# A change to a kernel

A Trainium2 kernel in raw Bass. Each change is traced through the code before it is run; then its result is given, and at the end why.

## The inputs

The reference program's inputs, by name, type and shape:

~~~text
x: float32 [32, 64, 256]
ctx_512: float32 [32, 64, 64]
L0_attn_q_w: float32 [256, 256]
L0_attn_q_b: float32 [256]
L0_attn_k_w: float32 [256, 256]
L0_attn_k_b: float32 [256]
L0_attn_v_w: float32 [256, 256]
L0_attn_v_b: float32 [256]
L0_attn_o_w: float32 [256, 256]
L0_attn_o_b: float32 [256]
L0_xattn_q_norm_w: float32 [256]
L0_xattn_k_norm_w: float32 [64]
L0_xattn_w_out: float32 [256, 256]
L0_ffn_Wq: float32 [256, 256]
L0_ffn_Wk: float32 [256, 256]
L0_ffn_Wv: float32 [256, 256]
L0_ffn_Wo: float32 [256, 256]
L0_ffn_w_ln1: float32 [256]
L0_ffn_w_ln2: float32 [256]
L0_ffn_Wr: float32 [8, 256]
L0_ffn_Wg: float32 [8, 512, 256]
L0_ffn_Wu: float32 [8, 512, 256]
L0_ffn_Wd: float32 [8, 256, 512]
L1_attn_w_qkv: float32 [384, 256]
L1_attn_b_qkv: float32 [384]
L1_attn_w_out: float32 [256, 256]
L1_attn_b_out: float32 [256]
L1_xattn_Wq: float32 [2048, 256]
L1_xattn_w_kc_q: float32 [16, 128, 192]
L1_xattn_w_kc_kv: float32 [16, 128, 64]
L1_xattn_W_qr: float32 [16, 192, 64]
L1_xattn_W_kr: float32 [16, 64, 64]
L1_xattn_Wo: float32 [256, 2048]
L1_ffn_weight_up: float32 [1024, 256]
L1_ffn_weight_down: float32 [256, 1024]
L1_ffn_norm_weight: float32 [256]
L1_ffn_gamma: float32 [256]
~~~

## The kernel

This version passes the check below. Parts that the changes do not touch are left out, as marked.

~~~python
from collections import namedtuple
from contextlib import ExitStack
import numpy as np
import concourse.bass as bass
from concourse import mybir
ALU = mybir.AluOpType
ACT = mybir.ActivationFunctionType
AX = mybir.AxisListType
F32 = mybir.dt.float32
BF16 = mybir.dt.bfloat16
F32R = mybir.dt.float32r
U32 = mybir.dt.uint32
# ... lines 13 to 15 left out
PAIRS = B // 2
# ... lines 17 to 42 left out
FFN = [("up", KC * HID), ("down", HID // P * D)]
EXPERT = [("gate", KC * I), ("up", KC * I), ("down", I // P * D)]
# ... lines 45 to 78 left out
def pipelined(eng, groups, per, stages, margin=2):
    deepest = max(lag for _, lag in stages)
    first = min(groups, -(-(deepest + margin) // per))
    for unit in range(first * per):
        for stage, lag in stages:
            if unit >= lag:
                stage((unit - lag) // per, (unit - lag) % per)
    if first < groups:
        with eng.Fori(first, groups) as i:
            for u in range(per):
                for stage, lag in stages:
                    stage(i + (u - lag) // per, (u - lag) % per)
    for unit in range(groups * per, groups * per + deepest):
        for stage, lag in stages:
            if unit - lag < groups * per:
                stage((unit - lag) // per, (unit - lag) % per)
# ... lines 95 to 102 left out
def decoder(nc, dram, out):
    with ExitStack() as ctx:
# ... lines 105 to 134 left out
        T, SM = part(tables, TABLES), part(small, SMALL)
# ... lines 136 to 154 left out
        ld = sems("ld", "x0 xt0 early0 x xt ctx tables causal small early l1a latent ffn expert0 expert1")
# ... lines 156 to 158 left out
        def stat_cols(slot, j, n=1):
            return stat[:, slot * 64 + j:slot * 64 + j + n]
        def dve_add_residual(L, i, slot, unit, pair, acc, out_ready, acc_times=1):
# ... lines 162 to 167 left out
            nc.vector.tensor_tensor(xn[:, slot], acc, X[:, pair, :], ALU.add).then_inc(L.s.y.sem, 1)
        def dve_norm_stats(L, unit, slot):
# ... lines 170 to 175 left out
            nc.vector.tensor_scalar(stat_cols(slot, 10), stat_cols(slot, 9), LN_EPS, None, ALU.add).then_inc(L.s.eps.sem, 1)
# ... lines 177 to 179 left out
        def dve_norm(L, unit, slot):
            wait_done(nc.vector, L.s.rstd, unit)
            nc.vector.tensor_scalar(xn[:, slot], xn[:, slot], stat_cols(slot, 8), stat_cols(slot, 11),
                                    ALU.subtract, ALU.mult).then_inc(L.s.xn.sem, 1)
        def pool_store_x(L, unit, slot, pair):
            wait_done(nc.gpsimd, L.s.xn if L.norm else L.s.y, unit)
            if L.twice:
                nc.gpsimd.tensor_tensor(X[:, pair, :], X[:, pair, :], xn[:, slot], ALU.add).then_inc(L.s.x_stored.sem, 1)
            else:
                nc.gpsimd.tensor_copy(X[:, pair, :], xn[:, slot]).then_inc(L.s.x_stored.sem, 1)
        def act_square(L, unit, slot):
            wait_done(nc.scalar, L.s.xn if L.norm else L.s.y, unit)
            wait_freed(nc.scalar, L.s.xtr if L.transposes else L.s.xo, unit, 2)
            nc.scalar.activation(xo[:, slot], xn[:, slot], ACT.Square, accum_out=stat_cols(slot, 12)).then_inc(L.s.ss.sem, 1)
        def dve_mean_square(L, unit, slot):
            wait_done(nc.vector, L.s.ss, unit)
            nc.vector.tensor_scalar(stat_cols(slot, 13), stat_cols(slot, 12), 1.0 / D, L.rms, ALU.mult,
                                    ALU.add).then_inc(L.s.ms.sem, 1)
        def pool_rms(L, unit, slot):
            wait_done(nc.gpsimd, L.s.ms, unit)
            nc.gpsimd.tensor_tensor(stat_cols(slot, 14), stat_cols(slot, 13), T.negsq, ALU.pow).then_inc(L.s.rr.sem, 1)
# ... lines 201 to 205 left out
            wait_freed(nc.tensor, L.s.xe, unit, 1)
            if L.v_ahead is not None:
                nc.tensor.wait_ge(L.s.vbd.sem, L.s.vbd.base + least(unit + 1 + L.v_ahead, PAIRS))
            if L.router:
                wait_freed(nc.tensor, L.s.lg, unit, 1)
            src = xo if L.rms else xn
            for kc in range(KC):
                mm = nc.tensor.transpose(ps[:, 5, kc * P:(kc + 1) * P], src[:, slot, kc * P:(kc + 1) * P], T.ident)
            mm.then_inc(L.s.xtr.sem, 1)
        def act_copy_xt(L, unit, slot):
            wait_done(nc.scalar, L.s.xtr, unit)
            if L.router:
                wait_freed(nc.scalar, L.s.xt_stored, unit, 2)
                wait_freed(nc.scalar, L.s.routed, unit, 2)
            for kc in range(KC):
                scale = L.xt_scale[:, kc:kc + 1] if L.xt_scale is not None else 1.0
                dst = xe[:, slot, kc, :] if L.router else XT[:, kc, bass.ds(unit * P, P)]
                a = nc.scalar.activation(dst, ps[:, 5, kc * P:(kc + 1) * P], ACT.Copy, scale=scale)
            a.then_inc(L.s.xe.sem, 1)
        def pool_store_xt(L, unit, slot, pair):
            wait_done(nc.gpsimd, L.s.xe, unit)
            high = x_parts[:, 0, :, bass.ds(pair * P, P)]
            nc.gpsimd.tensor_copy(high, xe[:, slot]).then_inc(L.s.x_high.sem, 1)
            wait_done(nc.gpsimd, L.s.x_high, unit)
            nc.gpsimd.tensor_tensor(x_parts[:, 1, :, bass.ds(pair * P, P)], xe[:, slot], high.bitcast(F32),
                                    ALU.subtract).then_inc(L.s.xt_stored.sem, 1)
        def wait_sublayer(eng, L):
            eng.wait_ge(L.s.x_stored.sem, L.s.x_stored.base + PAIRS)
            if L.router:
                wait_done(eng, L.s.lg, PAIRS - 1)
            if L.transposes:
                wait_done(eng, L.s.xt_stored if L.router else L.s.xe, PAIRS - 1)
            elif L.rms:
                wait_done(eng, L.s.xo, PAIRS - 1)
        lin = named(bias_x=True, norm=True, rms=1e-5, transposes=False, router=False, xt_scale=None, twice=False,
                              s=sems("lin", POST + " ready xts q_psum kv_psum qb kb vb low ex qk kvz kvz_masked att "
                                     "den rden an atr anT o xb vones"))
        qk = wk.kbd[:, 0:1024].rearrange("p (b n) -> p b n", b=2)
        qk_exp = wk.pT.rearrange("p (b n) -> p b n", b=2)
        v_one = wk.sd[:, 0:544].rearrange("p (b h n) -> p b h n", b=2, h=2)
        kvz = wk.sd[:, 544:1632].rearrange("p (b q n) -> p b q n", b=2, q=4)
        an = wk.qT.rearrange("p (b n) -> p b n", b=2)
        lin_rec = scores_inv
        def lin_pool():
            s = lin.s
            pool = nc.gpsimd
            pool.memset(v_one[:, :, :, 128:136], 1.0).then_inc(s.vones.sem, 1)
            cross_keys_pool()
            pool.wait_ge(ld.xt0.sem, ld.xt0.base + 16)
            pool.wait_ge(ld.x0.sem, ld.x0.base + 16)
            pool.wait_ge(ld.small.sem, ld.small.base + 16)
            pool.wait_ge(ld.tables.sem, ld.tables.base + 16)
            def load(i, k):
                u = 2 * i + k
                if isinstance(u, int) and u == FIRST:
                    pool.wait_ge(ld.xt.sem, ld.xt.base + 16)
                    pool.wait_ge(ld.x.sem, ld.x.base + 16)
                wait_freed(pool, s.kv_psum, u, 2)
                pool.tensor_copy(xts[:, k], XT[:, :, bass.ds(u * P, P)]).then_inc(s.xts.sem, 1)
# ... lines 265 to 273 stand in the diff
            pe.wait_ge(ld.early0.sem, ld.early0.base + 16)
            pe.wait_ge(ld.tables.sem, ld.tables.base + 16)
            def project(i, k):
                u = 2 * i + k
                wait_done(pe, s.xts, u)
                wait_freed(pe, s.qb, u, 2)
                for m in range(2):
                    for kc in range(KC):
                        mm = pe.matmul(ps[:, 2 + k, m * P:(m + 1) * P], early.l0_q[:, kc * D + m * P:kc * D + (m + 1) * P],
                                       xts[:, k, kc], start=kc == 0, stop=kc == 1)
                mm.then_inc(s.q_psum.sem, 1)
                wait_freed(pe, s.kb, u, 2)
                wait_freed(pe, s.vb, u, 2)
                for kc in range(KC):
                    mm = pe.matmul(ps[:, k, :], xts[:, k, kc], early.l0_kv[:, kc * 512:(kc + 1) * 512],
                                   start=kc == 0, stop=kc == 1)
                mm.then_inc(s.kv_psum.sem, 1)
            def sums(i, k):
                u = 2 * i + k
                wait_done(pe, s.qk, u)
                wait_done(pe, s.vb, u)
                pe.wait_ge(s.vones.sem, s.vones.base + 1)
                wait_freed(pe, s.kvz_masked, u, 1)
                for b in range(2):
                    for h in range(2):
                        r = slice(64 * b, 64 * b + 64)
                        mm = pe.matmul(ps[:, 4 + b, h * 136:(h + 1) * 136], qk[r, k, 256 + h * P:256 + (h + 1) * P],
                                       v_one[r, k, h, :], start=True, stop=True)
                mm.then_inc(s.kvz.sem, 1)
            def attend(i, k):
                u = 2 * i + k
                wait_done(pe, s.kvz_masked, u)
                wait_freed(pe, s.an, u, 1)
                for b in range(2):
                    for h in range(2):
                        mm = pe.matmul(ps[64 * b:64 * b + 64, 6, h * 136:(h + 1) * 136],
                                       qk[:, k, h * P + 64 * b:h * P + 64 * b + 64], kvz[:, k, 2 * b + h, :],
                                       start=True, stop=True)
                mm.then_inc(s.att.sem, 1)
            def turn(i, k):
                u = 2 * i + k
                wait_done(pe, s.an, u)
                wait_freed(pe, s.y, u, 1)
                for h in range(2):
                    mm = pe.transpose(ps[:, 7, 256 + h * P:256 + (h + 1) * P], an[:, k, h * P:(h + 1) * P], T.ident)
                mm.then_inc(s.atr.sem, 1)
            def project_out(i, k):
                u = 2 * i + k
                wait_done(pe, s.anT, u)
                wait_freed(pe, s.y, u, 1)
                for h in range(2):
                    mm = pe.matmul(ps[:, 7, 0:D], avT[:, k, h], early.l0_o[:, h * D:(h + 1) * D], start=h == 0, stop=h == 1)
                mm.then_inc(s.o.sem, 1)
            pipelined(pe, PAIRS // 2, 2, [(attend, 2), (project, 0), (sums, 1), (project_out, 3), (turn, 2)])
        def lin_act():
            s = lin.s
            act = nc.scalar
            act.wait_ge(ld.small.sem, ld.small.base + 16)
            act.wait_ge(ld.tables.sem, ld.tables.base + 16)
            act.activation(ident_bf[:, :], T.ident, ACT.Copy).then_inc(setup.ident.sem, 1)
            def bias_q(i, k):
                u = 2 * i + k
                wait_done(act, s.q_psum, u)
                wait_freed(act, s.att, u, 2)
                for m in range(2):
                    a = act.activation(qk[:, k, m * P:(m + 1) * P], ps[:, 2 + k, m * P:(m + 1) * P], ACT.Identity,
                                       bias=SM.l0_qb[:, m:m + 1])
                a.then_inc(s.qb.sem, 1)
            def exponent(i, k):
                u = 2 * i + k
                wait_done(act, s.low, u)
                act.activation(qk_exp[:, k], qk_exp[:, k], ACT.Exp).then_inc(s.ex.sem, 1)
            def copy_att(i, k):
                u = 2 * i + k
# ... lines 348 to 355 stand in the diff
            dve.wait_ge(ld.small.sem, ld.small.base + 16)
            dve.wait_ge(ld.tables.sem, ld.tables.base + 16)
            def bias_kv(i, k):
                u = 2 * i + k
                wait_done(dve, s.kv_psum, u)
                wait_freed(dve, s.kvz, u, 2)
                dve.tensor_tensor(qk[:, k, 256:512], ps[:, k, 0:256], SM.l0_kvb[:, 0:256], ALU.add).then_inc(s.kb.sem, 1)
                dve.tensor_tensor(v_one[:, k, :, 0:P], ps[:, k, 256:512].rearrange("p (h n) -> p h n", h=2),
                                  SM.l0_kvb[:, 256:512].rearrange("p (h n) -> p h n", h=2), ALU.add).then_inc(s.vb.sem, 1)
            def low(i, k):
                u = 2 * i + k
                wait_done(dve, s.qb, u)
                wait_done(dve, s.kb, u)
                wait_freed(dve, s.qk, u, 2)
                dve.tensor_scalar(qk_exp[:, k], qk[:, k], 0.0, None, ALU.min).then_inc(s.low.sem, 1)
            def elu(i, k):
                u = 2 * i + k
                wait_done(dve, s.ex, u)
                dve.scalar_tensor_tensor(out=qk[:, k], in0=qk[:, k], scalar=0.0, in1=qk_exp[:, k], op0=ALU.max,
                                         op1=ALU.add).then_inc(s.qk.sem, 1)
            def keep_heads(i, k):
                u = 2 * i + k
                wait_done(dve, s.kvz, u)
                wait_freed(dve, s.att, u, 2)
                mask = T.kvz_mask[:, None, :].broadcast_to([P, 2, 136])
                for b in range(2):
                    ins = dve.tensor_tensor(kvz[:, k, 2 * b:2 * b + 2, :], ps[:, 4 + b, 0:272].rearrange("p (h n) -> p h n", h=2),
                                            mask, ALU.mult)
                ins.then_inc(s.kvz_masked.sem, 1)
            def divide(i, k):
                u = 2 * i + k
                wait_done(dve, s.att, u)
                both = ps[:, 6, 0:272].rearrange("p (h n) -> p h n", h=2)
                den = scores_sum[:, k, :]
                dve.tensor_scalar(den.rearrange("p (h n) -> p h n", h=2), both[:, :, 128:136], 1e-6, None,
                                  ALU.add).then_inc(s.den.sem, 1)
                wait_done(dve, s.den, u)
                dve.reciprocal(lin_rec[:, k, :], den).then_inc(s.rden.sem, 1)
                wait_done(dve, s.rden, u)
                wait_freed(dve, s.atr, u, 2)
                for h in range(2):
                    rec = lin_rec[:, k, 8 * h:8 * h + 8, None].broadcast_to([P, 8, 16])
                    ins = dve.tensor_tensor(an[:, k, h * P:(h + 1) * P].rearrange("p (n e) -> p n e", n=8),
                                            both[:, h, 0:P].rearrange("p (n e) -> p n e", n=8), rec, ALU.mult)
                ins.then_inc(s.an.sem, 1)
            def post1(i, k):
                u = 2 * i + k
                dve_add_residual(lin, i, k, u, u, ps[:, 7, 0:D], s.o)
                dve_norm_stats(lin, u, k)
            def post3(i, k):
                u = 2 * i + k
                wait_freed(dve, lin.s.xo, u, 1)
                dve_mean_square(lin, u, k)
            def post4(i, k):
                u = 2 * i + k
                wait_done(dve, s.rr, u)
# ... lines 412 to 419 stand in the diff
        soft_sems = signals_of("soft", SOFT + " " + POST)
        counted = {n: 0 for n in (SOFT + " " + POST).split()}
        def soft(kind, drop, **k):
            signals = {}
            for n in counted:
                if n in drop.split():
                    continue
                signals[n] = Signal(soft_sems[n].sem, counted[n])
                times = k.get("upp", 1) if n in UNIT_STEPS else 1
                times *= {"rope": 3, "av": 2 if kind == "latent" else 1}.get(n, 1)
                counted[n] += 1 if n == "zero" else PAIRS * times
            if kind == "self0":
                signals["y"] = Signal(soft_sems["own_y"].sem)
            project = 1 if kind == "cross" else 0
            n = project + (1 if kind == "latent" else 2)
            turn_x = n + 5 if k.get("rms") else n + 4
            lags = named(project=project, scores=n, values_in=n + 1, turn=n + 2, out=n + 3, turn_x=turn_x, route=turn_x + 1)
            return named(**{**dict(lags=lags, kind=kind, upp=1, bias_x=False, norm=True, rms=None, transposes=True, router=False,
                                   xt_scale=None, v_ahead=3, masked=False, twice=False, s=named(**signals)), **k})
        QUANT = "xw amax gam inv_gam q1 q2 part down own_y"
        def only(names):
            return " ".join(n for n in counted if n not in names.split())
        cross = soft("cross", QUANT + " xt_stored x_high xts qk_psum v_psum xb avT1 routed lg", scale=0.25, rms=1e-5, xt_scale=SM.ln1, masked=True, v_ahead=None)
        causal_self = soft("self0", QUANT + " y rope qk_t xq kst xb avT1 stats aggr eps rstd xn", scale=0.25, norm=False, rms=1e-5,
                           xt_scale=SM.ln2, router=True, masked=True, twice=True)
        grouped = soft("self1", QUANT + " xt_stored x_high rope qk_t xq kst avT1 ss ms rr xo routed lg", scale=8.0 ** -0.5, bias_x=True, upp=2, v_ahead=1)
        latent = soft("latent", "x_high rope xq xts kbd qk_psum v_psum xb ss ms rr xo routed lg xtr xe xt_stored " + QUANT, scale=1.0,
                      v_ahead=None, transposes=False)
        ffn = soft("ffn", only("ss ms rr xw amax gam inv_gam q1 q2 xo xtr xe scored exped pt0 pt1 ptc0 ptc1 part down o y stats aggr "
                               "eps rstd xn x_stored"), transposes=False)
        qry = named(**signals_of("qry", "q mult add t out"), high=Signal(lin.s.ex.sem, PAIRS), low=Signal(lin.s.qk.sem, PAIRS),
                    sent=[Signal(ld.x0.sem, 16), Signal(ld.xt0.sem, 16)],
                    back=[Signal(ld.expert0.sem, 16 * E // 2), Signal(ld.expert1.sem, 16 * E // 2)])
        xq = wk.xts.rearrange("p (b n) -> p b n", b=2)
        kst = kT[:, :, 1, :]
        k_rope = mid[:, 0:1024].rearrange("p (t n) -> p t n", t=PAIRS)
        rope_w = mid[:, 1024:1536].rearrange("p (b n) -> p b n", b=2)
        k_tmp = mid[:, 1536:4608].rearrange("p (b t n) -> p b t n", b=3, t=PAIRS)
        qts = wk.kbd.rearrange("p (b h t) -> p b h t", b=2, h=8)
        fold_o = big[:, 4096:6144].rearrange("p (n c) -> p n c", n=8)
        cT = work[:, 0:1024].rearrange("p (n t) -> p n t", n=8)
        logits = sbuf("logits", [P, PAIRS, E])
        def at(L, i, k):
            return 2 * L.upp * i + k, k % 2, 2 * i + k // L.upp, k // L.upp, k % L.upp
        def run(eng, L, stages):
            pipelined(eng, PAIRS // 2, 2 * L.upp, stages, margin=2 * L.upp)
        def soft_pe(L):
            s, pe = L.s, nc.tensor
            def project(i, k):
                u, us, p, slot, a = at(L, i, k)
                if a:
                    return
                if L.kind in ("cross", "latent"):
                    if L.kind == "cross":
                        wait_done(pe, s.xq, p)
                        wait_freed(pe, s.q, p, 1)
                    wait_done(pe, s.kst, p)
                    wait_freed(pe, s.k, p, 1)
                    if L.kind == "cross":
# ... lines 479 to 535 left out
            def turn(i, k):
# ... lines 537 to 598 left out
            def turn_x(i, k):
# ... lines 600 to 610 left out
            stages = [(turn, g.turn), (scores, g.scores)] + ([(route, g.route)] if L.router else []) + [(project_out, g.out)]
            stages += ([(turn_x, g.turn_x)] if L.transposes else []) + [(project, g.project)]
            run(pe, L, stages + ([(project_values, g.values_in)] if L.kind in ("self0", "self1") else []) + [(values, g.turn)])
        def soft_act(L):
# ... lines 615 to 667 left out
            def exponent(i, k):
# ... lines 669 to 671 left out
            def square(i, k):
                u, us, p, slot, a = at(L, i, k)
                act_square(L, p, slot)
# ... lines 675 to 699 left out
            stages = [(copy_pt, g.turn)] + ([(copy_logits, g.route)] if L.router else []) + ([(square, g.out + 1)] if L.rms else [])
            stages += [(copy_xt, g.turn_x)] if L.transposes else []
            stages += [(exponent, g.scores), (copy_qkv, g.project)]
            stages += [(copy_av, g.turn), (spread_v, g.values_in)]
            run(act, L, stages)
        def soft_dve(L):
# ... lines 706 to 718 left out
            def inverse_sum(i, k):
                u, us, p, slot, a = at(L, i, k)
                wait_done(dve, s.exped, u)
                dve.tensor_reduce(scores_sum[:, us], sd[:, us].rearrange("p (n t) -> p n t", t=64), AX.X,
                                  ALU.add).then_inc(s.summed.sem, 1)
# ... lines 724 to 731 left out
            def spread_v(i, k):
# ... lines 733 to 738 left out
                for b in range(2):
                    rb = slice(64 * b, 64 * b + 64)
                    for x in range(2):
# ... lines 742 to 745 left out
                        ins = dve.tensor_tensor(dst, src, bias, ALU.add)
# ... lines 747 to 753 left out
            def add(p, slot):
# ... lines 755 to 758 left out
            stages = [(copy_pt, g.turn)] + ([(post(lambda p, slot: dve_scale_rms(L, p, slot)), g.out + 2)] if L.rms else [])
            if L.rms:
                stages += [(post(lambda p, slot: dve_mean_square(L, p, slot)), g.out + 1)]
            stages += [(top, g.scores), (below_top, g.scores), (post(add), g.out), (inverse_sum, g.scores)]
            if L.norm:
                stages += [(post(lambda p, slot: dve_norm(L, p, slot)), g.out)]
# ... lines 765 to 767 left out
        def soft_pool(L):
            s, pool = L.s, nc.gpsimd
            pool.memset(wk.vbd, 0.0).then_inc(s.zero.sem, 1)
            def load(i, k):
# ... lines 772 to 774 left out
                if L.kind in ("cross", "latent"):
# ... lines 776 to 791 left out
                    for m in range(2):
                        ins = pool.tensor_tensor(xq[:, slot, m * P:(m + 1) * P].rearrange("p (c g d) -> p c g d", c=2, g=4),
                                                 by_tile(xr)[:, m], by_tile(part2)[:, m], ALU.add)
# ... lines 795 to 798 left out
                if L.bias_x:
                    pool.tensor_tensor(X[:, p, :], X[:, p, :], SM.l1_ob, ALU.add).then_inc(s.xb.sem, 1)
# ... lines 801 to 813 left out
            def divide(i, k):
# ... lines 815 to 826 left out
            if L.rms:
                stages += [(post(lambda p, slot: pool_rms(L, p, slot)), g.out + 1)]
            if L.norm:
                stages += [(post(lambda p, slot: pool_rstd(L, p, slot)), g.out)]
            stages += [(divide, g.scores), (post(lambda p, slot: pool_store_x(L, p, slot, p)), g.out), (spread_k, g.project)]
            if L.router:
                stages += [(post(lambda p, slot: pool_store_xt(L, p, slot, p)), g.turn_x)]
            run(pool, L, stages)
        def cross_keys_dve():
# ... lines 836 to 847 left out
            step(dve.tensor_reduce(ss, sq, AX.X, ALU.add))
            dve.tensor_scalar(ss, ss, 1.0 / DC, 1e-5, ALU.mult, ALU.add).then_inc(s.key_ms.sem, 1)
# ... lines 850 to 858 left out
            dve.tensor_tensor(k_rope, sq, part2, ALU.add).then_inc(s.keys.sem, 1)
# ... lines 860 to 870 left out
        moe = sems("moe", "top idx gap ex one p1 p2 idxf hot hot1 hot2 cw cwe gu silu h h_high h_low w_high w_low down acc")
# ... lines 872 to 886 left out
        def route_dve():
# ... lines 888 to 897 left out
            dve.tensor_scalar(share[:, 1], share[:, 0], 1.0, None, ALU.add).then_inc(moe.one.sem, 1)
# ... lines 899 to 913 left out
            dve.tensor_tensor(cw[:, :, :].rearrange("p e t -> p t e"), hot[:, 0], hot[:, 1], ALU.add).then_inc(moe.cw.sem, 1)
# ... lines 915 to 919 left out
        def moe_pe():
            pe = nc.tensor
            def gate_up(i, k):
# ... lines 923 to 925 left out
                for m in range(MT):
                    j = MT * u + m
                    wait_freed(pe, moe.h, j, 2)
                    for n, name in enumerate(("gate", "up")):
                        for y, (a, b) in enumerate(PRODUCTS):
                            w = (expert[slot][a].gate, expert[slot][a].up)[n]
# ... lines 932 to 935 left out
            def down(i, k):
                u, us, e, slot, c = moe_place(i, k)
                for t in range(4):
                    j = 4 * u + t
                    wait_freed(pe, moe.acc, j, 4)
                    for m in range(MT):
                        if t == 0:
                            pe.wait_ge(moe.h_low.sem, MT * u + m + 1)
                        for y, (a, b) in enumerate(PRODUCTS):
                            mm = pe.matmul(ps[:, 4 + t, 0:D], hidden[:, us, a, m, t * P:(t + 1) * P],
                                           expert[slot][b].down[:, m * D:(m + 1) * D], start=m + y == 0, stop=m + y == MT + 1)
                    mm.then_inc(moe.down.sem, 1)
            pipelined(pe, E // 2, 2 * CHUNKS, [(gate_up, 0), (down, 1)])
        def moe_act():
            act = nc.scalar
            def gate(i, k):
                u, us, e, slot, c = moe_place(i, k)
                for m in range(MT + 1):
# ... lines 954 to 958 left out
                    if m == 0:
                        wait_freed(act, moe.down, u, 2, 4)
# ... lines 961 to 963 left out
            pipelined(act, E // 2, 2 * CHUNKS, [(gate, 0)])
        def moe_dve():
            dve = nc.vector
            def gated(i, k):
                u, us, e, slot, c = moe_place(i, k)
                wait_freed(dve, moe.down, u, 2, 4)
# ... lines 970 to 978 left out
            def accumulate(i, k):
# ... lines 980 to 982 left out
                for t in range(4):
                    wait_done(dve, moe.down, 4 * u + t)
# ... lines 985 to 987 left out
                    dve.scalar_tensor_tensor(out=X[:, q], in0=ps[:, 4 + t, 0:D], scalar=cwe[:, slot, q:q + 1], in1=X[:, q],
                                             op0=ALU.mult, op1=ALU.add).then_inc(moe.acc.sem, 1)
            pipelined(dve, E // 2, 2 * CHUNKS, [(gated, 0), (accumulate, 1)])
# ... lines 991 to 1013 left out
        norm = named(stats=Signal(moe.top.sem, PAIRS), aggr=Signal(moe.idx.sem, PAIRS), eps=Signal(moe.gap.sem, 1),
                     rstd=Signal(moe.ex.sem, 1), x=Signal(lin.s.an.sem, PAIRS), xtr=Signal(lin.s.atr.sem, PAIRS),
                     xe=Signal(lin.s.anT.sem, PAIRS))
# ... lines 1017 to 1019 left out
        def norm_dve():
# ... lines 1021 to 1027 left out
            dve.tensor_scalar(norm_rstd, norm_moments[:, :, 1], LN_EPS, None, ALU.add).then_inc(norm.eps.sem, 1)
# ... lines 1029 to 1048 left out
        fold = named(**signals_of("fold", "psum act dve kv"), low=Signal(lin.s.low.sem, PAIRS),
                     x_high=Signal(lin.s.kb.sem, PAIRS), x_low=Signal(lin.s.vb.sem, PAIRS))
# ... lines 1051 to 1100 left out
        def fold_copies_dve():
# ... lines 1102 to 1115 left out
            for at0 in range(8):
                dve.wait_ge(fold.act.sem, H1 + 8 + at0 + 1)
                dve.tensor_tensor(fold_s[1][:, at0 // 2, at0 % 2], fold_s_full[:, at0 // 2, at0 % 2],
                                  fold_s[0][:, at0 // 2, at0 % 2].bitcast(F32), ALU.subtract).then_inc(fold.low.sem, 1)
# ... lines 1120 to 1129 left out
        def rotate_kv_dve():
# ... lines 1131 to 1139 left out
            dve.tensor_tensor(ctx_tok[:, :, :], t1, t2, ALU.add).then_inc(fold.kv.sem, 1)
# ... lines 1141 to 1145 left out
        def query_pe():
# ... lines 1147 to 1161 left out
            def to_keys(i, k):
                u = 4 * i + k
                wait_freed(pe, qry.out, u, 1, 2)
                for pair in range(2):
                    pe.wait_ge(qry.low.sem, qry.low.base + 3 * u + 2 + pair)
# ... lines 1167 to 1172 left out
            pipelined(pe, TOK // GT, 4, [(make, 0), (to_keys, 1)])
# ... lines 1174 to 1176 left out
        def query_dve():
            dve = nc.vector
            def low(u, t, b):
                wait_rotated_freed(dve, u, t)
                wait_done(dve, qry.high, 3 * u + t)
                dve.tensor_tensor(rotated[:, 1, t], turned[:, b, 0::2], rotated[:, 0, t].bitcast(F32), ALU.subtract).then_inc(qry.low.sem, 1)
            def mult(i, k):
                u = 4 * i + k
                for t in range(3):
# ... lines 1186 to 1188 left out
                    wait_freed(dve, qry.low, j, 2)
# ... lines 1190 to 1194 left out
                    if t:
                        low(u, t - 1, 1 - b)
                    elif not (isinstance(u, int) and u < 1):
                        low(u - 1, 2, 1 - b)
            pipelined(dve, TOK // GT, 4, [(mult, 0)])
            low(4 * (TOK // GT) - 1, 2, (3 * 3 + 2) % 2)
        def query_pool():
            pool = nc.gpsimd
            def combine(i, k):
                u = 4 * i + k
                for t in range(3):
# ... lines 1206 to 1209 left out
                    pool.tensor_tensor(turned[:, b, 2], turned[:, b, 2], turned[:, b, 3], ALU.add).then_inc(qry.add.sem, 1)
            pipelined(pool, TOK // GT, 4, [(combine, 0)])
        def query_act():
            act = nc.scalar
            def high(i, k):
                u = 4 * i + k
                for t in range(3):
                    b = (3 * k + t) % 2
                    wait_rotated_freed(act, u, t)
                    wait_done(act, qry.add, 3 * u + t)
# ... lines 1220 to 1226 left out
            pipelined(act, TOK // GT, 4, [(copy, 1), (high, 0)])
        def query_sync():
            sp = nc.sync
            for u in range(4 * (TOK // GT)):
                for pair in range(2):
                    sp.wait_ge(qry.out.sem, 2 * u + pair + 1)
                    at0 = u // 4 * GT
                    sp.dma_start(q_lat[:, 2 * (u % 4) + pair, at0:at0 + GT], outgoing[:, pair]).then_inc(qry.sent[pair].sem, 16)
            sp.dma_start(mid[:, 0:4096], dram["ffn"]).then_inc(ld.ffn.sem, 16)
            for n in range(2):
                wait_done(sp, qry.sent[n], 4 * (TOK // GT) - 1, 16)
            for p in range(PAIRS):
                wait_freed(sp, latent.s.scored, p, 2)
                sp.dma_start(qts[:, p % 2], q_lat[:, :, p * P:(p + 1) * P]).then_inc(qry.back[p % 2].sem, 16)
        tern = sems("tern", "sums total mean inv scaled rounded up down gs")
        fw = part(mid, FFN)
        up_q = XT[:, 0, 0:KC * HID // 2].bitcast(BF16)
        tst = sbuf("tst", [P, 8])
        xq_t = sbuf("xq_t", [P, 2, KC, P], BF16)
        gs = small[:, pieces(SMALL)[0]["f_gamma"][0]:pieces(SMALL)[0]["f_gamma"][1]]
        def ternary_dve():
            dve = nc.vector
            dve.wait_ge(ld.ffn.sem, 16)
            for n, w in enumerate((fw.up, fw.down)):
                dve.tensor_reduce(tst[:, n:n + 1], w, AX.X, ALU.add, apply_absolute_value=True).then_inc(tern.sums.sem, 1)
            dve.wait_ge(tern.total.sem, 1)
            dve.tensor_scalar(tst[:, 2:4], ps[:, 0, 0:2], 1.0 / (D * HID), 1e-8, ALU.mult, ALU.max).then_inc(tern.mean.sem, 1)
            dve.wait_ge(tern.mean.sem, 1)
            dve.reciprocal(tst[:, 4:6], tst[:, 2:4]).then_inc(tern.inv.sem, 1)
            dve.wait_ge(tern.inv.sem, 1)
            for n, w in enumerate((fw.up, fw.down)):
                dve.tensor_scalar(w, w, tst[:, 4 + n:5 + n], ROUND, ALU.mult, ALU.add).then_inc(tern.scaled.sem, 1)
                dve.wait_ge(tern.scaled.sem, n + 1)
                dve.tensor_scalar(w, w, ROUND, 1.0, ALU.subtract, ALU.min).then_inc(tern.rounded.sem, 1)
                dve.wait_ge(tern.rounded.sem, n + 1)
                dve.tensor_scalar((up_q, down_q)[n], w, -1.0, None, ALU.max).then_inc((tern.up, tern.down)[n].sem, 1)
            dve.tensor_scalar(gs, SM.f_gamma, tst[:, 3:4], None, ALU.mult).then_inc(tern.gs.sem, 1)
        def ternary_pe():
            nc.tensor.wait_ge(tern.sums.sem, 2)
            nc.tensor.matmul(ps[:, 0, 0:2], ones[:, :], tst[:, 0:2], start=True, stop=True).then_inc(tern.total.sem, 1)
        ffn_pT = big_r[:, 0:4096].rearrange("p (b x n t) -> p b x n t", b=2, x=2, n=8)
        down_q = mid_r[:, KC * HID:KC * HID + HID // P * D]
        def run_ffn(eng, stages):
            pipelined(eng, PAIRS // 4, 4, [((lambda i, k, f=f: f(4 * i + k, k % 2, k)), lag) for f, lag in stages], margin=4)
        def ffn_act():
            s, act = ffn.s, nc.scalar
            def square(p, slot, quad):
                wait_freed(act, s.xo, p, 2)
                act.activation(xo[:, slot], X[:, p, :], ACT.Square, accum_out=stat_cols(slot, 12)).then_inc(s.ss.sem, 1)
            def copy_x(p, slot, quad):
                wait_done(act, s.xtr, p)
                wait_freed(act, s.scored, p, 2)
                act.activation(xq_t[:, slot], ps[:, 5, 0:256].rearrange("p (k t) -> p k t", k=KC), ACT.Copy).then_inc(s.xe.sem, 1)
            def gate(p, slot, quad):
                wait_done(act, s.scored, p)
                wait_done(act, s.part, p)
                wait_freed(act, s.pt1, p, 2)
                for n in range(2):
                    ins = act.activation(sd[:, slot, n * 512:(n + 1) * 512], ps[:, n, :], ACT.Silu, scale=stat_cols(quad, 20))
                ins.then_inc(s.exped.sem, 1)
            def high_part(p, slot, quad):
                wait_freed(act, s.o, p, 2)
                for half, full in enumerate((s.pt0, s.pt1)):
# ... lines 1290 to 1296 stand in the diff
                                (lambda p, slot, quad: pool_store_x(ffn, p, slot, p), 6)])
        def ffn_dve():
            s, dve = ffn.s, nc.vector
            xw = wk.xe.rearrange("p (b n) -> p b n", b=2)
            def mean_square(p, slot, quad):
                dve_mean_square(named(s=s, rms=1e-6), p, slot)
            def quantize(p, slot, quad):
                wait_done(dve, s.rr, p)
                wait_freed(dve, s.q1, p, 2)
                dve.scalar_tensor_tensor(out=xw[:, slot], in0=X[:, p, :], scalar=stat_cols(slot, 14), in1=SM.f_nw, op0=ALU.mult,
                                         op1=ALU.mult).then_inc(s.xw.sem, 1)
                wait_done(dve, s.xw, p)
                dve.tensor_reduce(stat_cols(slot, 16), xw[:, slot], AX.X, ALU.max, apply_absolute_value=True).then_inc(s.amax.sem, 1)
                wait_done(dve, s.amax, p)
                dve.tensor_scalar(stat_cols(slot, 17), stat_cols(slot, 16), 1e-8, None, ALU.max).then_inc(s.gam.sem, 1)
                wait_done(dve, s.gam, p)
                wait_freed(dve, s.exped, p, 4)
                dve.reciprocal(stat_cols(slot, 18), stat_cols(slot, 17)).then_inc(s.inv_gam.sem, 1)
                dve.tensor_scalar(stat_cols(quad, 20), stat_cols(slot, 17), 1.0 / 127.0, tst[:, 2:3], ALU.mult,
                                  ALU.mult).then_inc(s.part.sem, 1)
                wait_done(dve, s.inv_gam, p)
                dve.tensor_scalar(xw[:, slot], xw[:, slot], 127.0, stat_cols(slot, 18), ALU.mult, ALU.mult).then_inc(s.q1.sem, 1)
                wait_done(dve, s.q1, p)
                dve.tensor_scalar(xw[:, slot], xw[:, slot], ROUND, ROUND, ALU.add, ALU.subtract).then_inc(s.q2.sem, 1)
                wait_done(dve, s.q2, p)
                wait_freed(dve, s.xtr, p, 2)
                dve.tensor_scalar(xo[:, slot], xw[:, slot], 127.0, -127.0, ALU.min, ALU.max).then_inc(s.xo.sem, 1)
            def low_part(p, slot, quad):
                for half in range(2):
                    dve.wait_ge(s.ptc0.sem, s.ptc0.base + 2 * p + half + 1)
                    high = ffn_pT[:, slot, 0, 4 * half:4 * half + 4]
                    dve.tensor_tensor(ffn_pT[:, slot, 1, 4 * half:4 * half + 4], ps[:, 2 + half, :].rearrange("p (n t) -> p n t", n=4),
                                      high.bitcast(F32), ALU.subtract).then_inc(s.ptc1.sem, 1)
            def add(p, slot, quad):
                wait_done(dve, s.o, p)
                wait_freed(dve, s.x_stored, p, 2)
                dve.tensor_tensor(xn[:, slot], ps[:, 7, 0:D], gs, ALU.mult).then_inc(s.down.sem, 1)
                wait_done(dve, s.down, p)
# ... lines 1335 to 1341 stand in the diff
            pe.wait_ge(tern.down.sem, 1)
            def turn_x(p, slot, quad):
                wait_done(pe, s.xo, p)
                wait_freed(pe, s.xe, p, 1)
                for kc in range(KC):
                    mm = pe.transpose(ps[:, 5, kc * P:(kc + 1) * P], xo[:, slot, kc * P:(kc + 1) * P], T.ident)
                mm.then_inc(s.xtr.sem, 1)
            def up(p, slot, quad):
                wait_done(pe, s.xe, p)
                wait_freed(pe, s.exped, p, 1)
                for n in range(2):
                    for kc in range(KC):
                        mm = pe.matmul(ps[:, n, :], xq_t[:, slot, kc], up_q[:, kc * HID + n * 512:kc * HID + (n + 1) * 512],
                                       start=kc == 0, stop=kc == 1)
                mm.then_inc(s.scored.sem, 1)
            def turn(p, slot, quad):
                wait_done(pe, s.exped, p)
                for half, full in ((0, s.pt0), (1, s.pt1)):
                    if not (isinstance(p, int) and p < 1):
                        pe.wait_ge(s.ptc1.sem, s.ptc1.base + 2 * p - 1 + half)
                    for n in range(4):
                        mm = pe.transpose(ps[:, 2 + half, n * P:(n + 1) * P], sd[:, slot, (4 * half + n) * P:(4 * half + n + 1) * P],
                                          T.ident)
                    mm.then_inc(full.sem, 1)
            def down(p, slot, quad):
                wait_done(pe, s.ptc1, p, 2)
                wait_freed(pe, s.y, p, 1)
                for n in range(8):
                    for x in range(2):
# ... lines 1371 to 1377 stand in the diff
        @block.sync
        def _(sp):
            x_rows, x_cols = dram["x"].rearrange("(t p) c -> p t c", p=P), dram["x_t"].rearrange("p (k t) -> p k t", k=KC)
            sp.dma_start(ctx_tok[:, :, :], dram["ctx"].rearrange("(t p) c -> p t c", p=P)).then_inc(ld.ctx.sem, 16)
            sp.dma_start(tables[:, :], dram["tables"]).then_inc(ld.tables.sem, 16)
            sp.dma_start(small[:, :], dram["small"]).then_inc(ld.small.sem, 16)
            sp.dma_start(XT[:, :, 0:FIRST * P], x_cols[:, :, 0:FIRST * P]).then_inc(ld.xt0.sem, 16)
            sp.dma_start(big[:, 0:2048], dram["early"][:, 0:2048]).then_inc(ld.early0.sem, 16)
            sp.dma_start(X[:, 0:FIRST], x_rows[:, 0:FIRST]).then_inc(ld.x0.sem, 16)
            sp.dma_start(XT[:, :, FIRST * P:], x_cols[:, :, FIRST * P:]).then_inc(ld.xt.sem, 16)
            sp.dma_start(X[:, FIRST:], x_rows[:, FIRST:]).then_inc(ld.x.sem, 16)
            sp.dma_start(big[:, 2048:4624], dram["early"][:, 2048:]).then_inc(ld.early.sem, 16)
            sp.dma_start(big[:, 12288:12800], dram["causal"]).then_inc(ld.causal.sem, 16)
            sp.dma_start(raw[0], dram["experts"][0]).then_inc(ld.expert0.sem, 16)
            wait_sublayer(sp, cross)
            for e in range(1, E):
                if e >= 2:
                    sp.wait_ge(moe.down.sem, 4 * CHUNKS * (e - 1))
                sp.dma_start(raw[e % 2], dram["experts"][e]).then_inc((ld.expert0, ld.expert1)[e % 2].sem, 16)
            sp.wait_ge(moe.down.sem, 4 * CHUNKS * E)
            sp.dma_start(mid[:, 0:1920], dram["l1a"]).then_inc(ld.l1a.sem, 16)
            sp.dma_start(big[:, :], dram["latent"]).then_inc(ld.latent.sem, 16)
            query_sync()
            y = out.rearrange("(t p) c -> p t c", p=P)
            for q in range(4):
                wait_done(sp, LAST.s.x_stored, 4 * q + 3)
                sp.dma_start(y[:, 4 * q:4 * q + 4], X[:, 4 * q:4 * q + 4, :]).then_inc(stored.y.sem, 16)
            sp.wait_ge(stored.y.sem, 64)
        @block.gpsimd
        def _(pool):
            pool.memset(ones[:, :], 1.0).then_inc(setup.ones.sem, 1)
            lin_pool()
            wait_sublayer(pool, lin)
            split_expert(0)
            pool.wait_ge(prep.s.keys.sem, 1)
            pool.wait_ge(prep.s.rope_w.sem, 3)
            soft_pool(cross)
            wait_sublayer(pool, cross)
            soft_pool(causal_self)
            wait_sublayer(pool, causal_self)
            moe_pool()
            pool.wait_ge(moe.acc.sem, 16 * E)
            norm_pool()
            pool.wait_ge(norm.xe.sem, norm.xe.base + PAIRS // 2)
            soft_pool(grouped)
            wait_sublayer(pool, grouped)
            split_x_pool()
            pool.wait_ge(fold.kv.sem, 4)
            query_pool()
            pool.wait_ge(qry.out.sem, TOK // GT * 8)
            soft_pool(latent)
            wait_sublayer(pool, latent)
            ffn_pool()
        @block.tensor
        def _(pe):
            lin_pe()
            wait_sublayer(pe, lin)
            pe.wait_ge(ld.early.sem, 16)
            pe.wait_ge(setup.causal.sem, 1)
# ... lines 1437 to 1451 left out
            pe.wait_ge(fold.low.sem, fold.low.base + 8)
# ... lines 1453 to 1460 left out
        def _(act):
            lin_act()
            wait_sublayer(act, lin)
# ... lines 1464 to 1484 left out
        def _(dve):
            cross_keys_dve()
            lin_dve()
            wait_sublayer(dve, lin)
# ... lines 1489 to 1520 left out
def layouts(i):
# ... lines 1522 to 1547 left out
    ffn = {"up": halves(i["L1_ffn_weight_up"].T), "down": halves(i["L1_ffn_weight_down"].T)}
    experts = [pack({"gate": halves(i["L0_ffn_Wg"][e].T), "up": halves(i["L0_ffn_Wu"][e].T),
                     "down": halves(i["L0_ffn_Wd"][e].T)}, EXPERT) for e in range(E)]
    return {
        "x": np.ascontiguousarray(x), "x_t": halves(np.ascontiguousarray(x.T)), "ctx": i["ctx_512"].reshape(TOK, DC),
        "tables": shape_tables(), "causal": causal_table(), "small": pack(small, SMALL), "early": pack(early, EARLY),
        "l1a": pack(l1a, L1A), "latent": pack(latent, LATENT), "ffn": pack(ffn, FFN), "experts": np.stack(experts, 0),
# ... lines 1555 to 1566 left out
~~~

## The check

Each version is built for the chip and then run in the instruction-level simulator with its race detector on. The run must end, and the outputs must be finite and agree with the reference within bounds. A version can fail by a data race, a semaphore race, a deadlock, NaN or inf, wrong values, a read of memory that it has not written, or a refusal by the build. The simulator fills memory that was never written with NaN and refuses most reads of bytes that still belong to an earlier tile. The race detector takes semaphore waits and drains, with what follows from them, as order. Queue order serves between TensorE's matmuls and transposes, except in the row-tile case below; on another engine it does not order a compute instruction's write after an earlier compute instruction's read, whatever the distance. It also counts as data races, when nothing orders them, two engines on one PSUM bank and 32-partition quadrant, reads included; two matmuls from different row tiles of one tiling mode into one bank and quadrant; and two Pool instructions in which different Q7 cores both read or both write the same 16 partitions, the cores being counted from each operand's start partition. A wait on an engine's compute instruction covers its earlier compute instructions. Most reads of SBUF or PSUM bytes last written under another tensor's name are refused, padding included.

## Change 1, to the kernel above

~~~diff
--- before.py
+++ after.py
@@ -265,9 +265,9 @@
                 pool.tensor_tensor(X[:, u, :], X[:, u, :], SM.l0_ob, ALU.add).then_inc(s.xb.sem, 1)
             pipelined(pool, PAIRS // 2, 2, [
                 (load, 0),
+                (lambda i, k: pool_rms(lin, 2 * i + k, k), 5),
                 (lambda i, k: pool_rstd(lin, 2 * i + k, k), 4),
-                (lambda i, k: pool_store_x(lin, 2 * i + k, k, 2 * i + k), 4),
-                (lambda i, k: pool_rms(lin, 2 * i + k, k), 4)])
+                (lambda i, k: pool_store_x(lin, 2 * i + k, k, 2 * i + k), 4)])
         def lin_pe():
             s = lin.s
             pe = nc.tensor
@@ -348,8 +348,8 @@
                 wait_done(act, s.atr, u)
                 wait_freed(act, s.o, u, 2)
                 act.activation(avT[:, k], ps[:, 7, 256:512].rearrange("p (a t) -> p a t", a=2), ACT.Copy).then_inc(s.anT.sem, 1)
-            pipelined(act, PAIRS // 2, 2, [(bias_q, 0), (exponent, 0), (copy_att, 2),
-                                            (lambda i, k: act_square(lin, 2 * i + k, k), 3)])
+            pipelined(act, PAIRS // 2, 2, [(lambda i, k: act_square(lin, 2 * i + k, k), 4), (bias_q, 0), (exponent, 0),
+                                            (copy_att, 2)])
         def lin_dve():
             s = lin.s
             dve = nc.vector
@@ -412,8 +412,8 @@
                 dve.tensor_scalar(XT[:, :, bass.ds(u * P, P)], xn[:, k].rearrange("p (a c) -> p a c", a=2),
                                   stat_cols(k, 14), None, ALU.mult).then_inc(s.xo.sem, 1)
             pipelined(dve, PAIRS // 2, 2, [
-                (divide, 2), (bias_kv, 0), (low, 0), (keep_heads, 1), (post1, 3), (elu, 0),
-                (lambda i, k: dve_norm(lin, 2 * i + k, k), 3), (post3, 3), (post4, 3)])
+                (post4, 5), (divide, 2), (bias_kv, 0), (low, 0), (post3, 4), (keep_heads, 1), (post1, 3), (elu, 0),
+                (lambda i, k: dve_norm(lin, 2 * i + k, k), 3)])
         SOFT = ("rope qk_t xts xq kst qk_psum v_psum q k kbd vbd scored maxed subbed exped summed inv normed pt0 pt1 ptc0 ptc1 "
                 "av avT avT1 o xb routed lg zero xw amax gam inv_gam q1 q2 part down own_y x_high")
         UNIT_STEPS = "scored maxed subbed exped summed inv normed pt0 pt1 ptc0 ptc1 av avT".split()
@@ -1290,7 +1290,7 @@
                     wait_done(act, full, p)
                     act.activation(ffn_pT[:, slot, 0, 4 * half:4 * half + 4], ps[:, 2 + half, :].rearrange("p (n t) -> p n t", n=4),
                                    ACT.Copy).then_inc(s.ptc0.sem, 1)
-            run_ffn(act, [(high_part, 4), (copy_x, 2), (gate, 3), (square, 0)])
+            run_ffn(act, [(gate, 3), (copy_x, 2), (high_part, 4), (square, 0)])
         def ffn_pool():
             run_ffn(nc.gpsimd, [(lambda p, slot, quad: pool_rstd(ffn, p, slot), 6),
                                 (lambda p, slot, quad: pool_rms(ffn, p, slot), 0),
@@ -1335,7 +1335,7 @@
                 dve.scalar_tensor_tensor(out=xn[:, slot], in0=X[:, p, :], scalar=2.0, in1=xn[:, slot], op0=ALU.mult,
                                          op1=ALU.add).then_inc(s.y.sem, 1)
                 dve_norm_stats(ffn, p, slot)
-            run_ffn(dve, [(add, 6), (low_part, 4), (quantize, 1), (lambda p, slot, quad: dve_norm(ffn, p, slot), 6), (mean_square, 0)])
+            run_ffn(dve, [(add, 6), (quantize, 1), (low_part, 4), (lambda p, slot, quad: dve_norm(ffn, p, slot), 6), (mean_square, 0)])
         def ffn_pe():
             s, pe = ffn.s, nc.tensor
             pe.wait_ge(tern.up.sem, 1)
@@ -1371,7 +1371,7 @@
                         mm = pe.matmul(ps[:, 7, 0:D], ffn_pT[:, slot, x, n], down_q[:, n * D:(n + 1) * D],
                                        start=n + x == 0, stop=n + x == 8)
                 mm.then_inc(s.o.sem, 1)
-            run_ffn(pe, [(turn, 4), (turn_x, 2), (down, 5), (up, 3)])
+            run_ffn(pe, [(up, 3), (turn_x, 2), (turn, 4), (down, 5)])
         STOP = 6
         LAST = {1: lin, 2: cross, 3: None, 4: grouped, 5: latent, 6: ffn}[STOP]
         block = ctx.enter_context(nc.Block())
~~~

### Trace

1. Hunks in order.
 - `lin_pool`: `pool_rms` goes from lag 4 (last) to lag 5 (second). It touches stat columns 13 and 14 and semaphores ms, rr.
 - `lin_act`: `act_square` goes from lag 3 (last) to lag 4 (first). It touches xn, xo, column 12 and ss.
 - `lin_dve`: `post4` goes 3 to 5 (first), and `post3` goes 3 to 4 (after `low`). They touch XT, columns 12 to 14, ms and xo.
 - `ffn_act`: `gate` and `high_part` swap places (sd, ffn_pT, banks 0 to 3).
 - `ffn_dve`: `quantize` now precedes `low_part`.
 - `ffn_pe`: the order becomes up, turn_x, turn, down. FFN lags are unchanged.

2. Does the new lin order deadlock? Take tick U.
 - Pool: load(U), rms(U-5), rstd(U-4), store(U-4).
 - ACT: square(U-4), bias_q(U), exponent(U), copy_att(U-2).
 - DVE: post4(U-5), divide(U-2), bias_kv(U), low(U), post3(U-4), keep_heads(U-1), post1(U-3), elu(U), norm(U-3).
 
 The latest-looking wait is norm(U-3) on rstd(U-3), which Pool issues in tick U+1 behind load(U+1) and rms(U-4). load(U+1) needs kv_psum(U-1), an old PE result. rms(U-4) needs ms(U-4) from post3(U-4), which stands before norm in DVE tick U. No cycle there.

3. The other moved waits, same tick.
 - post3(U-4) needs ss(U-4). square(U-4) heads ACT tick U and needs xn(U-4), the end of DVE tick U-1, and xo(U-6), the start of that tick.
 - post3 also has `wait_freed(dve, lin.s.xo, u, 1)`, which is xo(U-5); post4(U-5) opens DVE tick U.
 - post4(U-5) needs rr(U-5), Pool tick U after load(U). Its ms(U-5) comes from DVE tick U-1.
 - low(U) needs bias_q(U), which now sits behind square(U-4), already satisfiable.
 
 With PE unchanged, attend(U-2) uses keep_heads(U-2) from DVE tick U-1, project(U) uses load(U), and sums(U-1) uses elu(U-1). turn(U-2) needs y(U-3) from DVE tick U, which itself needs only project_out(U-3), issued earlier in PE's tick. All edges point backwards.

4. The ends, with `PAIRS` 16 as the four output stores of four imply. In the prologue, post3(0) skips its freed wait, and at U=5 post4(0) runs before post3(1), which needs xo at 1. The Pool and DVE loops start at ceil(7/2)=4, so lag 5 begins at unit 3; the ACT loop starts at 3, so square begins at unit 2 and its distance 2 stays non-negative. The k value is (u-lag)%2, matching the unit's parity. At the end, DVE tick 18 does post3(14) then norm(15); Pool tick 19 does rms(14) then rstd(15); ACT and DVE tick 19 do square(15) and post3(15); Pool tick 20 does rms(15) and DVE tick 20 post4(15). Every stage still runs 16 times, so the semaphores later reused with base `PAIRS` keep their counts.

5. Is xn overwritten while post4 still reads it? post1(U-3) writes the slot that post4(U-5) reads in the same DVE tick, and queue order does not protect that. Between them post3(U-4) waits for xo(U-5), post4's own increment. Concretely, at U=7 post4(2) reads slot 0, post3(3) waits for xo of unit 2, then post1(4) writes slot 0. ACT's read of xn(U-5) is covered by the ss wait in post3(U-5). Pool's store(U-5) is issued in tick U-1, before rms(U-5), whose rr post4 awaited; a wait covers earlier Pool work.

6. Stat columns at two slots.
 - Column 12: square(U-4) overwrites what post3(U-6) read; it waits xo(U-6), which follows that read.
 - Column 13: post3(U-4) overwrites what rms(U-6) read; xo(U-5) implies rr(U-5), later than that read.
 - Column 14: rms(U-5) overwrites what post4(U-7) read; ms(U-5) was issued after DVE awaited xo(U-6).
 - Columns 8 to 11: norm_stats(U-3), and for column 11 rstd(U-3) on Pool behind it, overwrites what norm(U-5) read; ss(U-5), awaited at tick U-1, depends on xn(U-5).
 
 XT columns: post4(u) writes after rr(u), long after Pool's load(u). The xo scratch of square has no reader in lin, because `transposes=False`.

7. The bodies of `dve_add_residual` and part of `dve_norm_stats` are left out. Could they contain a wait on a distance of one that post4 at lag 5 cannot meet? They are shared with the soft layers, which printed lags run as scale at out+2, mean square at out+1, add at out in that order: the same spacing as lin now has. That gives no sign of such a wait.

8. FFN deadlock, tick U. PE up(U-3) needs xe(U-3) and exped(U-4), both ACT tick U-1. turn_x(U-2) needs xo(U-2), DVE tick U-1. turn(U-4) needs exped(U-4) and low_part(U-5), both a tick old. down(U-5) needs y(U-6), which opens DVE tick U, whose o(U-6) is PE tick U-1. ACT gate(U-3) needs up(U-3), first on PE, and pt1(U-5); copy_x(U-2) needs turn_x(U-2); high_part(U-4) needs turn(U-4) and o(U-6). DVE quantize(U-1) needs rr(U-1) from Pool tick U-1, xtr(U-3) and exped(U-5); low_part(U-4) follows high_part(U-4). norm(U-6) needs rstd(U-6) after add(U-6). No edge closes a cycle.

9. FFN hazards under the swaps. Does anything lean on the old ACT order? Square(p) dumps into `xo[:, slot]`, which turn_x(p-2) reads, yet it awaits only xo(p-2). The cover is copy_x(p-2), which waits xtr(p-2) and precedes square(p) in the same ACT tick. The new list keeps copy_x before square: at U=2, copy_x(0) then square(2). This one is held by order of waits alone, and it is kept.

10. The rest of FFN. sd: gate(p) waits pt1(p-2). Banks 0 and 1: up(p) waits exped(p-1). Banks 2 and 3: turn waits ptc1 at 2p-1+half, and low_part waits ptc0 per half, so ACT and DVE never read one bank together. Bank 5: xe(p-1). Bank 7: y(p-1). ffn_pT: high_part waits o(p-2), and low_part inherits it. xw in quantize(p): rr(p) goes back through ss(p) to xo(p-2), covering the last read. Column 20 by quad waits exped(p-4). No operand or shape changes, so legality is untouched.

11. Weighing. No fault was met. The riskiest new access is post1's write of xn after the delayed post4 read; `wait_freed(dve, lin.s.xo, u, 1)` in post3 closes it. Residual doubt lies in the unprinted helper lines. The forecast is a pass.

Verdict before the run: it passes the check (chance of passing: 91 in 100).

### Result

The version passed the check.

## Why change 1 passed

A near version deadlocked:

~~~text
DeadlockException: Deadlock detected!
simulate(): machine quiescent with 22 timeline(s) still parked — deadlock:
  core 0 I-10966: parked on SemWait { wait: SyncWait { sync_type: semaphore, id: 126, ant_name: Some("lin_ss"), wait_mode: sem_ge_imm, wait_value: Some(1), wait_reg: None }, receive_overhead_ns: 7 }
  core 0 I-1693: parked on SemWait { wait: SyncWait { sync_type: semaphore, id: 119, ant_name: Some("lin_y"), wait_mode: sem_ge_imm, wait_value: Some(2), wait_reg: None }, receive_overhead_ns: 29 }
[cut]
~~~

From that version to this one:

~~~diff
--- before.py
+++ after.py
@@ -349,6 +349,6 @@
                 wait_freed(act, s.o, u, 2)
                 act.activation(avT[:, k], ps[:, 7, 256:512].rearrange("p (a t) -> p a t", a=2), ACT.Copy).then_inc(s.anT.sem, 1)
-            pipelined(act, PAIRS // 2, 2, [(bias_q, 0), (exponent, 0), (copy_att, 2),
-                                            (lambda i, k: act_square(lin, 2 * i + k, k), 4)])
+            pipelined(act, PAIRS // 2, 2, [(lambda i, k: act_square(lin, 2 * i + k, k), 4), (bias_q, 0), (exponent, 0),
+                                            (copy_att, 2)])
         def lin_dve():
             s = lin.s
~~~

The place where this could most easily have broken is one cycle inside a single trip U of the lin pipelines.

On the vector engine, `post3` now has lag 4 and stands before `post1` at lag 3, so post1(U-3) waits behind post3(U-4). `dve_mean_square` inside `post3` waits for ss(U-4), which `act_square` raises on the scalar engine in the same trip. On the tensor engine, turn(U-2) runs `wait_freed(pe, s.y, u, 1)` and so needs y(U-3) from post1(U-3). `copy_att`, also in that trip, waits for atr(U-2) from that turn.

The near version listed `act_square` after `(copy_att, 2)`. At U=4, post3(0) needs ss 1, square(0) stood behind copy_att(2), copy_att(2) needed turn(2), turn(2) needed y at 2, and post1(1) stood behind post3(0). The message prints two of these waits: `lin_ss` with value 1 and `lin_y` with value 2. They are likely post3(0) and turn(2), as the message names no code line.

In the passing version `act_square` heads the scalar list. square(0) then needs only xn(0), from norm(0) in trip 3, and post3(0) proceeds. The rule comes from the code's waits and from in-order issue: the Trainium skill's PSUM page calls the ScalarE and VectorE queues strict FIFO.

On a chip. No chip run of this version is shown, and a pass in the simulator leaves that open.

The trace in hindsight. The forecast was right. Step 3 decided it: it has "square(U-4) heads ACT tick U" and sees that turn(U-2) needs y(U-3) from the same trip. It never joins copy_att(U-2) to these, so the cycle that the order prevents goes unnamed.

Step 3 is false where it says y(U-3) "itself needs only project_out(U-3)". post1(U-3) also stands behind post3(U-4), and so needs ss(U-4) and xo(U-5).

Step 7 rested on the left-out bodies of `dve_add_residual` and `dve_norm_stats`; step 6 leaned on unprinted lines for columns 8 to 11. The run settles step 7's doubt about a hidden wait. Step 11 ranked the overwrite of xn as riskiest, but the near version broke by stage order.

To carry over. When a software-pipelined stage is moved ahead of a younger stage on one engine, follow the producer of its wait through everything queued before it on the other engine in the same trip, with the first unit's numbers. Here the position of `act_square` relative to `copy_att` decided between a run and a deadlock.
